# Start-up reordering of the fused four-layer graph kernel: x loaded per block on the scalar queue, the transposed diagonal moved within its PSUM bank, transposed-block stores delayed, and tensor-engine warm-up

A Trainium2 kernel in raw Bass, reviewed for correctness before it was run.

## The reference

~~~python
import numpy as np
import jax
import jax.numpy as jnp
def _softmax(x, axis=-1):
    return jax.nn.softmax(x, axis=axis)
def _gelu(x):
    return jax.nn.gelu(x, approximate=True)
def _silu(x):
    return jax.nn.silu(x)
def _sigmoid(x):
    return jax.nn.sigmoid(x)
def _layernorm(x, axis=-1, eps=1e-05):
    m = jnp.mean(x, axis=axis, keepdims=True)
    v = jnp.var(x, axis=axis, keepdims=True)
    return (x - m) / jnp.sqrt(v + eps)
def _scatter_add(tgt, idx, src, axis=0):
    return tgt.at[idx].add(src)
def _segment_sum(src, seg, n):
    return jax.ops.segment_sum(src, seg, n)
kernel_name = 'mk_adj_resnorm_d4_adj_r2_ce3f48'
def setup_inputs(seed: int=0):
    np.random.seed(seed)
    _w = jnp.asarray
    def _rec_inputs():
        import jax
        import jax.numpy as jnp
        _gk = jax.random.key(seed)
        x = 0.0001732 + 1 * jax.random.normal(jax.random.fold_in(_gk, 1), (5120, 64), jnp.float32)
        _a = jax.random.bernoulli(jax.random.fold_in(_gk, 2), 0.00078125, (5120, 5120))
        _af = _a.astype(jnp.float32)
        _af = _af * jax.random.uniform(jax.random.fold_in(_gk, 3), (5120, 5120), jnp.float32, 0.05, 0.02)
        adj = _af
        return (x, adj)
    x, adj = _rec_inputs()
    def _L0_gnn_setup():
        import jax, jax.numpy as jnp
        import numpy as np
        N_USERS = 2048
        N_ITEMS = 3072
        EMB = 64
        LN_EPS = 1e-05
        key = jax.random.key(seed)
        ks = jax.random.split(key, 10)
        N = N_USERS + N_ITEMS
        ego = jax.random.normal(ks[0], (N, EMB), jnp.float32)
        adj = (jax.random.uniform(ks[1], (N, N), jnp.float32) < 0.01).astype(jnp.float32) * 0.02
        xav = float(np.sqrt(6.0 / (EMB + EMB)))
        W_u = jax.random.uniform(ks[2], (EMB, EMB), jnp.float32, -xav, xav)
        W_i = jax.random.uniform(ks[3], (EMB, EMB), jnp.float32, -xav, xav)
        diag_u = jax.random.uniform(ks[4], (N_USERS,), jnp.float32, 0.99, 1.01)
        diag_i = jax.random.uniform(ks[5], (N_ITEMS,), jnp.float32, 0.99, 1.01)
        par_u = jax.random.uniform(ks[6], (2,), jnp.float32, 0.0, 0.99)
        par_i = jax.random.uniform(ks[7], (2,), jnp.float32, 0.0, 0.99)
        ln_gamma = jnp.ones((EMB,), jnp.float32)
        ln_beta = jnp.zeros((EMB,), jnp.float32)
        return {'ego_embeddings': ego, 'adj': adj, 'W_u': W_u, 'diag_u': diag_u, 'par_u': par_u, 'W_i': W_i, 'diag_i': diag_i, 'par_i': par_i, 'ln_gamma': ln_gamma, 'ln_beta': ln_beta}
    _L0_gnn_all = _L0_gnn_setup()
    _L0_gnn_in = {k: v for k, v in _L0_gnn_all.items() if k in ('W_u', 'diag_u', 'par_u', 'W_i', 'diag_i', 'par_i', 'ln_gamma', 'ln_beta')}
    del _L0_gnn_all
    def _L1_gnn_setup():
        import jax, jax.numpy as jnp
        import numpy as np
        F_CONST = 1.0
        B_CONST = 0.1
        R_CONST = 0.01
        N, DIM = (4096, 64)
        key = jax.random.key(seed)
        k1, k2 = jax.random.split(key)
        x = jax.random.uniform(k1, (N, DIM), dtype=jnp.float32)
        A = jax.random.uniform(k2, (N, N), dtype=jnp.float32)
        return {'t': 0, 'x': x, 'A': A}
    _L1_gnn_all = _L1_gnn_setup()
    _L1_gnn_in = {k: v for k, v in _L1_gnn_all.items() if k in ()}
    del _L1_gnn_all
    def _L2_gnn_setup():
        import jax, jax.numpy as jnp
        import numpy as np
        N, D_IN, D_OUT = (8192, 64, 64)
        AVG_DEG = 32.0
        L2_EPS = 1e-12
        key = jax.random.key(seed)
        kx, ka, kw, kb = jax.random.split(key, 4)
        X = jax.random.normal(kx, (N, D_IN), dtype=jnp.float32)
        adj = (jax.random.uniform(ka, (N, N)) < AVG_DEG / N).astype(jnp.float32)
        bound = 1.0 / np.sqrt(2 * D_IN)
        W = jax.random.uniform(kw, (2 * D_IN, D_OUT), dtype=jnp.float32, minval=-bound, maxval=bound)
        b = jax.random.uniform(kb, (D_OUT,), dtype=jnp.float32, minval=-bound, maxval=bound)
        return {'X': X, 'adj': adj, 'W': W, 'b': b}
    _L2_gnn_all = _L2_gnn_setup()
    _L2_gnn_in = {k: v for k, v in _L2_gnn_all.items() if k in ('W', 'b')}
    del _L2_gnn_all
    def _L3_gnn_setup():
        import jax, jax.numpy as jnp
        import numpy as np
        N, IN_F, OUT_F, K = (8192, 64, 64, 4)
        key = jax.random.key(seed)
        k1, k2, k3 = jax.random.split(key, 3)
        x = jax.random.normal(k1, (N, IN_F), dtype=jnp.float32)
        L_scaled = jax.random.normal(k2, (N, N), dtype=jnp.float32) / np.sqrt(N)
        fan_in, fan_out = (K * IN_F, OUT_F)
        bound = np.sqrt(6.0 / (fan_in + fan_out))
        weight = jax.random.uniform(k3, (K, IN_F, OUT_F), dtype=jnp.float32, minval=-bound, maxval=bound)
        bias = jnp.zeros((OUT_F,), dtype=jnp.float32)
        return {'x': x, 'L_scaled': L_scaled, 'weight': weight, 'bias': bias}
    _L3_gnn_all = _L3_gnn_setup()
    _L3_gnn_in = {k: v for k, v in _L3_gnn_all.items() if k in ('weight', 'bias')}
    del _L3_gnn_all
    return {'x': x, 'adj': adj, 'L0_gnn_W_u': _L0_gnn_in['W_u'], 'L0_gnn_diag_u': _L0_gnn_in['diag_u'], 'L0_gnn_par_u': _L0_gnn_in['par_u'], 'L0_gnn_W_i': _L0_gnn_in['W_i'], 'L0_gnn_diag_i': _L0_gnn_in['diag_i'], 'L0_gnn_par_i': _L0_gnn_in['par_i'], 'L0_gnn_ln_gamma': _L0_gnn_in['ln_gamma'], 'L0_gnn_ln_beta': _L0_gnn_in['ln_beta'], 'L2_gnn_W': _L2_gnn_in['W'], 'L2_gnn_b': _L2_gnn_in['b'], 'L3_gnn_weight': _L3_gnn_in['weight'], 'L3_gnn_bias': _L3_gnn_in['bias']}
def reference(x, adj, L0_gnn_W_u, L0_gnn_diag_u, L0_gnn_par_u, L0_gnn_W_i, L0_gnn_diag_i, L0_gnn_par_i, L0_gnn_ln_gamma, L0_gnn_ln_beta, L2_gnn_W, L2_gnn_b, L3_gnn_weight, L3_gnn_bias):
    import jax
    import jax.numpy as jnp
    def _L0_gnn_ref(ego_embeddings, adj, W_u, diag_u, par_u, W_i, diag_i, par_i, ln_gamma, ln_beta):
        import jax, jax.numpy as jnp
        import numpy as np
        N_USERS = 2048
        N_ITEMS = 3072
        EMB = 64
        LN_EPS = 1e-05
        nu = diag_u.shape[0]
        res = ego_embeddings
        ego_u = ego_embeddings[:nu]
        ego_i = ego_embeddings[nu:]
        u = par_u[0] * par_u[1] * (diag_u[:, None] * ego_u @ W_u) + ego_u
        i = par_i[0] * par_i[1] * (diag_i[:, None] * ego_i @ W_i) + ego_i
        e = jnp.concatenate([u, i], axis=0)
        h = adj @ (adj.T @ e)
        mu = jnp.mean(h, axis=-1, keepdims=True)
        var = jnp.var(h, axis=-1, keepdims=True)
        out = (h - mu) * jax.lax.rsqrt(var + LN_EPS) * ln_gamma + ln_beta + res
        return out
    def _L1_gnn_ref(t, x, A):
        import jax, jax.numpy as jnp
        import numpy as np
        F_CONST = 1.0
        B_CONST = 0.1
        R_CONST = 0.01
        N, DIM = (4096, 64)
        Ax = A @ x
        outer = R_CONST * jnp.sum(x * Ax, axis=1, keepdims=True)
        return F_CONST - B_CONST * x - outer
    def _L2_gnn_ref(X, adj, W, b):
        import jax, jax.numpy as jnp
        import numpy as np
        N, D_IN, D_OUT = (8192, 64, 64)
        AVG_DEG = 32.0
        L2_EPS = 1e-12
        deg = jnp.clip(jnp.sum(adj, axis=1, keepdims=True) + 1.0, 1.0, None)
        h_neigh = (adj @ X + X) / deg
        concat = jnp.concatenate([X, h_neigh], axis=1)
        z = concat @ W + b
        out = jax.nn.relu(z)
        norm = jnp.linalg.norm(out, axis=1, keepdims=True)
        return out / jnp.maximum(norm, L2_EPS)
    def _L3_gnn_ref(x, L_scaled, weight, bias):
        import jax, jax.numpy as jnp
        import numpy as np
        N, IN_F, OUT_F, K = (8192, 64, 64, 4)
        Tx_prev2 = x
        Tx_prev1 = L_scaled @ x
        out = Tx_prev2 @ weight[0]
        if K > 1:
            out = out + Tx_prev1 @ weight[1]
        for k in range(2, K):
            Tx_curr = 2.0 * (L_scaled @ Tx_prev1) - Tx_prev2
            out = out + Tx_curr @ weight[k]
            Tx_prev2, Tx_prev1 = (Tx_prev1, Tx_curr)
        return out + bias
    x = _layernorm(x + _L0_gnn_ref(x, adj, L0_gnn_W_u, L0_gnn_diag_u, L0_gnn_par_u, L0_gnn_W_i, L0_gnn_diag_i, L0_gnn_par_i, L0_gnn_ln_gamma, L0_gnn_ln_beta), axis=-1)
    x = _layernorm(x + _L1_gnn_ref(0, x, adj), axis=-1)
    x = _layernorm(x + _L2_gnn_ref(x, adj, L2_gnn_W, L2_gnn_b), axis=-1)
    x = _layernorm(x + _L3_gnn_ref(x, adj, L3_gnn_weight, L3_gnn_bias), axis=-1)
    return x
_drawn_inputs = setup_inputs
def setup_inputs(seed=0):
    import zlib
    import numpy as np
    out = dict(_drawn_inputs(seed))
    spreads = {'L0_gnn_ln_gamma': (1.0, 0.2), 'L0_gnn_ln_beta': (0.0, 0.1), 'L3_gnn_bias': (0.0, 0.1)}
    factors = {'L0_gnn_diag_u': 8.0, 'L0_gnn_W_i': 6.447, 'L0_gnn_diag_i': 8.0, 'L2_gnn_b': 4.502}
    for name, (base, spread) in spreads.items():
        noise = np.random.default_rng([zlib.crc32(name.encode()), seed]).standard_normal(out[name].shape)
        drawn = base * np.exp(spread * noise) if base else spread * noise
        out[name] = jnp.asarray(drawn.astype(out[name].dtype))
    for name, factor in factors.items():
        out[name] = (out[name] * factor).astype(out[name].dtype)
    return out
~~~

## The kernel before

This version passed the check below.

Parts that the change does not touch are left out, as marked.

~~~python
from contextlib import ExitStack
import concourse.bass as bass
from concourse import mybir
F32 = mybir.dt.float32
ALU = mybir.AluOpType
ACT = mybir.ActivationFunctionType
AX = mybir.AxisListType
P = 128
LN_EPS = 1e-5
L2_EPS = 1e-12
def build(nc, x, adj, w_u, diag_u, par_u, w_i, diag_i, par_i, gamma, beta, l2_w, l2_b, l3_w, l3_b, out):
    N, F = x.shape
    BLK = 512
    NB = N // BLK
    TB = BLK // P
    NT = N // P
    UB = diag_u.shape[0] // BLK
    UT = UB * TB
    SWEEPS = 6
    HEAD = (0,) + (SWEEPS - 1) * (2,)
    SLOW_ENDS = (1, 2)
    QUICK_ENDS = (3, 4)
    REACH = 12
    HOLD, HELD = (3, 5), 3
    HT = TB // 2
    RING, NAT, NAT_FAR = 12, 6, 2
    SLOTS = 16
    BLOCKS = NB * NB
    COLUMN = NB // 2
    assert NB % 2 == 0 and RING >= NB + 2 and RING + NAT - NAT_FAR == SLOTS
    at_dram = nc.dram_tensor("a_transposed", [NB, NB, P, TB * BLK], F32, kind="Internal").ap()
    a_blocks = adj.rearrange("(t p) j -> p t j", p=P)
    x_rows = x.rearrange("(t p) f -> p t f", p=P)
    out_rows = out.rearrange("(t p) f -> p t f", p=P)
    ctx = ExitStack()
    with ctx:
        def sb(name, shape, dt=F32):
            return ctx.enter_context(nc.sbuf_tensor(name, shape, dt))
        def pb(name):
            return ctx.enter_context(nc.psum_tensor(name, [P, BLK], F32))
        def sem(name):
            return ctx.enter_context(nc.semaphore(name))
        blk = sb("blk", [P, SLOTS, TB, BLK])
        rows = sb("rows", [P, NT, F])
        part = sb("part", [P, N])
        row_part = sb("row_part", [P, NT, NB])
        inv_deg = sb("inv_deg", [P, NT])
        u_rows = sb("u_rows", [P, TB, F])
        u_turned = sb("u_turned", [P, BLK])
# ... lines 50 to 55 left out
        power_out = sb("power_out", [P, TB])
        ident = sb("ident", [P, P])
        ident2 = sb("ident2", [P, F])
        w0 = sb("w0", [P, 2, F])
        first_copy = sb("first_copy", [P, 1])
        w2x = sb("w2x", [P, 2, F])
# ... lines 62 to 64 left out
        wide = sb("wide", [P, 2, 2, F])
        diag_flat = sb("diag_flat", [NT, P])
        diag = sb("diag", [P, NT])
        par = sb("par", [P, 2, 2])
        par_prod = sb("par_prod", [P, 2])
        vec = sb("vec", [P, 4, F])
        minus_half = sb("minus_half", [P, TB])
        with nc.sbuf_tensor("nat_far", [P, NAT_FAR, TB, BLK], F32) as nat_far, \
                nc.sbuf_tensor("e", [P, NT, F], F32) as e_rows:
            pass
        vectors = sb("vectors", [P, NT, 2, F])
        base = sb("base", [P, NT, F])
        ps_t = [pb(f"ps_turn{k}") for k in range(TB)]
        ps_u = [pb(f"ps_u{k}") for k in range(2)]
        ps_h = [pb(f"ps_h{k}") for k in range(2)]
        back_halves = [ps[:, :].rearrange("p (t h f) -> p t f h", t=TB, h=2) for ps in ps_u]
        ps_both = ps_u
        ps_own = [ps_h, [ps_u[0], ps_t[2]]]
        yw = [[ps_t[n][:, :].rearrange("p (t k f) -> p t k f", t=TB, k=2)[:, :, k, :] for k in range(2)]
              for n in range(2)]
        yw_wide = [ps_t[n][:, :].rearrange("p (t g) -> p t g", t=TB) for n in range(2)]
        y_halves = [ps_t[n][:, :].rearrange("p (t h f) -> p t f h", t=TB, h=2) for n in range(2)]
        ps_xt = ps_t[3]
        xw = [ps_t[2][:, 0:HT * P].rearrange("p (t f) -> p t f", t=HT),
              ps_t[3][:, HT * P:TB * P].rearrange("p (t f) -> p t f", t=HT)]
        x_in_turned = [u_turned[:, 0:HT * P], part[:, 0:HT * P]]
        xw_even = ps_u[1][:, 0:HT * F].rearrange("p (t f) -> p t f", t=HT)
        xw_odd = [ps[:, HT * P:HT * P + HT * F].rearrange("p (t f) -> p t f", t=HT) for ps in ps_h]
        consts_loaded = sem("consts_loaded")
        par_loaded = sem("par_loaded")
        weights_loaded = sem("weights_loaded")
        x_first_loaded = sem("x_first_loaded")
        x_loaded = sem("x_loaded")
        ident_ready = sem("ident_ready")
        diag_turned = sem("diag_turned")
        x_closed = sem("x_closed")
        xt_ready = sem("xt_ready")
        xt_copied = sem("xt_copied")
        xw_ready = sem("xw_ready")
        xw_used = sem("xw_used")
        e_ready = sem("e_ready")
        nat_loaded = [sem(f"nat_loaded{k}") for k in range(NAT)]
        nat_summed = sem("nat_summed")
        u_added = sem("u_added")
        u_copied = sem("u_copied")
# ... lines 110 to 120 left out
        own_copied = sem("own_copied")
        kept = sem("kept")
        own_added = sem("own_added")
        y_added = sem("y_added")
        y_back = sem("y_back")
        y_used = sem("y_used")
        var_ready = sem("var_ready")
        pow_ready = sem("pow_ready")
        rows_ready = sem("rows_ready")
        out_ready = sem("out_ready")
        stored = sem("stored")
        block = ctx.enter_context(nc.Block())
        N_CONSTS, N_X_LOADS, N_WEIGHTS = 4, 3, 20
        N_ROOTS = 6 * NB
        BASES = (1, 2)
        def at(s, r):
            return NB - 1 - r if s % 2 == 0 else r
        BOTH, END, BEGIN = range(3)
        blocks = []
        after, mid, ahead = {}, {}, {}
        def then(what, s, r, where=None):
            after.setdefault(len(blocks), []).append((what, s, r))
            if where is not None:
                where.setdefault(len(blocks), []).append((what, s, r))
        for s in range(SWEEPS):
# ... lines 146 to 156 left out
            else:
                def diagonal(rows):
                    for r in rows:
                        blocks.append((s, r, r, BEGIN))
                        then("keep", s, r)
# ... lines 162 to 165 left out
                for r in range(head + 1, NB):
                    blocks += [(s, r, q, BOTH) for q in range(r - 1)]
                    if r % 2 == 1 and head + 2 < r < NB - 1:
                        diagonal(late)
                        late = []
# ... lines 171 to 209 left out
        def nat_slot(n):
            return RING + n % NAT if n % NAT < NAT - NAT_FAR else None
        def nat(n):
            return nat_far[:, n % NAT - (NAT - NAT_FAR)] if nat_slot(n) is None else blk[:, nat_slot(n)]
        left_turned = {n % RING: n for n in range(BLOCKS - RING, BLOCKS)}
        left_nat = {nat_slot(n): n for n in range(BLOCKS - NAT, BLOCKS) if nat_slot(n) is not None}
        spans, span_of = [[(i, NB - 1), []] for i in range(NB)], []
        for b, (s, r, q, which) in enumerate(blocks):
            key = at(s, r), at(s, q)
            found = [n for n in range(len(spans)) if spans[n][0] == key
                     and (n < NB and not spans[n][1]
                          or spans[n][1] and (b - spans[n][1][-1] <= REACH or s in HOLD and q < r <= HELD))]
            if found:
                spans[found[-1]][1].append(b)
                span_of.append(found[-1])
            else:
                span_of.append(len(spans))
                spans.append([key, [b]])
        slot_of = [(BLOCKS - NB + i) % RING for i in range(NB)]
        last_use = [0] * SLOTS
        for slot in range(SLOTS):
            if slot in left_nat:
                last_use[slot] = left_nat[slot] - 2 * BLOCKS
            elif left_turned[slot] < BLOCKS - NB:
                last_use[slot] = left_turned[slot] - BLOCKS
            else:
                last_use[slot] = spans[left_turned[slot] % NB][1][-1]
# ... lines 237 to 245 left out
        def raw(slot):
            return blk[:, slot]
        def half(k):
            return slice(k % 2 * F, (k % 2 + 1) * F)
        def y_parts(s, r):
            return slice(0, P) if s == SWEEPS - 1 or r <= HEAD[s] else half(s - 1)
        @block.sync
        def _(sp):
            for n in range(BLOCKS):
                j, i = divmod(n, NB)
                if n >= NAT:
                    sp.wait_ge(turned, TB * (n - NAT + 1))
                    sp.wait_ge(u_added, n - NAT + 1)
                    sp.wait_ge(nat_summed, n - NAT + 1)
                sp.dma_start(nat(n), a_blocks[:, i * TB:(i + 1) * TB, j * BLK:(j + 1) * BLK])\
                    .then_inc(nat_loaded[n % NAT], 16)
                if n == 0:
                    sp.dma_start(rows[:, 0:4 * TB, :], x_rows[:, 0:4 * TB, :]).then_inc(x_first_loaded, 16)
                    sp.dma_start(par[:, 0, :], par_u.partition_broadcast(P)).then_inc(par_loaded, 16)
                    sp.dma_start(par[:, 1, :], par_i.partition_broadcast(P)).then_inc(par_loaded, 16)
                if n == 1:
                    sp.dma_start(rows[:, 4 * TB:NT, :], x_rows[:, 4 * TB:NT, :]).then_inc(x_loaded, 16)
                    for h in range(2):
                        sp.dma_start(w0[half(h), 1, :], w_i).then_inc(x_loaded, 16)
            n_there = [0] * RING
            def wait_stored(n):
                if n_there[n % RING] < n // RING + 1:
                    n_there[n % RING] = n // RING + 1
                    sp.wait_ge(at_stored[n % RING], 16 * n_there[n % RING])
            for (i, j), slot, b in loads:
                wait_stored(NB * j + i)
                if slot < RING:
                    wait_stored(left_turned[slot])
                if b >= 0:
                    sp.wait_ge(block_done, b + 1)
                elif slot < RING:
                    sp.wait_ge(multiplied, left_turned[slot] + 1)
                else:
                    sp.wait_ge(turned, TB * (left_nat[slot] + 1))
                    sp.wait_ge(u_added, left_nat[slot] + 1)
                    sp.wait_ge(nat_summed, left_nat[slot] + 1)
                sp.dma_start(raw(slot).rearrange("p t n -> p (t n)"), at_dram[i, j])\
                    .then_inc(raw_loaded[slot], 16)
            for r in range(NB):
                sp.wait_ge(out_ready, r + 1)
                i = at(SWEEPS - 1, r)
                sp.dma_start(out_rows[:, i * TB:(i + 1) * TB, :], rows[:, i * TB:(i + 1) * TB, :])\
                    .then_inc(stored, 16)
            sp.wait_ge(stored, 16 * NB)
        @block.gpsimd
        def _(pool):
            nc.gpsimd.memset(ident[:, :], 0.0).then_inc(ident_ready, 1)
            pool.wait_ge(ident_ready, 1)
            nc.gpsimd.affine_select(out=ident[:, :], in_=ident[:, :], compare_op=ALU.not_equal, fill=1.0,
                                    base=0, pattern=[[-1, P]], channel_multiplier=1).then_inc(ident_ready, 1)
            with pool.Fori(0, N_ROOTS) as n:
                pool.wait_ge(var_ready, n + 1)
                nc.gpsimd.tensor_tensor(power_out[:, :], power_in[:, :], minus_half[:, :], ALU.pow)\
                    .then_inc(pow_ready, 1)
        @block.scalar
        def _(act):
            def const(dst, src, loaded=consts_loaded):
                act.dma_start(dst, src).then_inc(loaded, 16)
            const(diag_flat[0:UT, :], diag_u.rearrange("(t p) -> t p", p=P))
            const(diag_flat[UT:NT, :], diag_i.rearrange("(t p) -> t p", p=P))
            for h in range(2):
                const(w0[half(h), 0, :], w_u)
            act.wait_ge(ident_ready, 2)
            nc.scalar.activation(first_copy[:, :], ident[:, 0:1], ACT.Copy)
            def load_rows_of_l0():
                for k, v in enumerate((gamma, beta, l2_b, l3_b)):
                    const(vec[:, k, :], v.partition_broadcast(P), weights_loaded)
            def load_x_weights():
                for h in range(2):
                    const(w2x[half(h), 0, :], l2_w[0:F, :], weights_loaded)
                    const(w2x[half(h), 1, :], l2_w[F:2 * F, :], weights_loaded)
                    const(w3x[half(h), 0, :], l3_w[0], weights_loaded)
                    const(w3x[half(h), 1, :], l3_w[2], weights_loaded)
            def load_turn_weights():
                for h in range(2):
                    const(twice[half(h), 0, :], l2_w[F:2 * F, :], weights_loaded)
                    const(twice[half(h), 1, :], l3_w[3], weights_loaded)
                    for k in range(2):
                        const(wide[half(h), k, 1, :], l3_w[k + 1], weights_loaded)
            def store(n):
                j, i = divmod(n, NB)
                act.wait_ge(at_evacuated, TB * (n + 1))
                act.dma_start(at_dram[i, j], blk[:, n % RING].rearrange("p t n -> p (t n)"))\
                    .then_inc(at_stored[n % RING], 16)
            for n in range(BLOCKS):
                if n >= RING:
                    act.wait_ge(multiplied, n - RING + 1)
                    act.wait_ge(at_stored[n % RING], 16 * (n // RING))
                for t in range(TB):
                    act.wait_ge(turned, TB * n + t + 1)
                    nc.scalar.activation(blk[:, n % RING, t, :], ps_t[t][:, :], ACT.Copy)\
                        .then_inc(at_evacuated, 1)
                    if t == 0 and n % 2 == 1:
                        store(n - 1)
                if n % 2 == 1:
                    store(n)
                if n == NB + 1:
                    load_rows_of_l0()
                if n == NB + 5:
                    load_x_weights()
                if n == NB + 9:
                    load_turn_weights()
            def keep_own(b, s, r):
                act.wait_ge(block_done, b)
                act.wait_ge(y_back, NB * s + r + 1)
                i = at(s, r)
                parts = half(s - 1) if (s, r) in in_both else slice(0, P)
                nc.scalar.activation(part[parts, i * BLK:(i + 1) * BLK], ps_own[s == 0][r % 2][parts, :],
                                     ACT.Copy).then_inc(own_copied, 1)
            for b in sorted(after):
                for what, s, r in after[b]:
                    if what == "keep":
                        keep_own(b, s, r)
                    if what == "copy_x":
                        m = NB * (s - BASES[0]) + r
                        act.wait_ge(rows_ready, NB * s + r + 1)
                        nc.scalar.activation(x_close[:, :, :],
                                             vectors[:, at(s, r) * TB:(at(s, r) + 1) * TB, s % 2, :],
                                             ACT.Copy).then_inc(x_closed, 1)
                        if m > 0:
                            act.wait_ge(xw_ready, NB * s + r)
                        act.wait_ge(xt_ready, NB * s + r + 1)
                        nc.scalar.activation(u_turned[:, 0:HT * P], ps_xt[:, 0:HT * P], ACT.Copy)\
                            .then_inc(xt_copied, 1)
        @block.tensor
        def _(pe):
            pe.wait_ge(ident_ready, 2)
            def turn_diag():
                pe.wait_ge(consts_loaded, 16 * N_CONSTS)
                pe.matmul(ps_u[1][:, 0:NT], diag_flat[:, :], ident[0:NT, 0:NT], start=True, stop=True)\
                    .then_inc(diag_turned, 1)
            def turn_x_in(i):
                pe.wait_ge(x_first_loaded, 16)
                if i > 3:
                    pe.wait_ge(x_loaded, 16 * N_X_LOADS)
                if i > 1:
                    pe.wait_ge(xw_used, i - 1)
                for u in range(HT):
                    mm = pe.transpose(ps_h[i % 2][:, u * P:(u + 1) * P],
                                      rows[:, i * TB + 2 * u:i * TB + 2 * u + 2, :].rearrange("p t f -> p (t f)"),
                                      ident[:, :])
                mm.then_inc(xt_ready, 1)
            def times_w(i):
                pe.wait_ge(xt_copied, i + 1)
                if i > 0:
                    pe.wait_ge(xw_used, i)
                for t in range(TB):
                    xw_t = (xw_even if t % 2 == 0 else xw_odd[i % 2])[:, t // 2, :]
                    mm = pe.matmul(xw_t, x_in_turned[i % 2][half(t), t // 2 * P:(t // 2 + 1) * P],
                                   w0[half(t), int(i >= UB), :], start=True, stop=True)
                mm.then_inc(xw_ready, 1)
            def turn_block(n):
                pe.wait_ge(nat_loaded[n % NAT], 16 * (n // NAT + 1))
                for t in range(TB):
                    if n > 0:
                        pe.wait_ge(at_evacuated, TB * (n - 1) + t + 1)
                    for c in range(TB):
                        mm = pe.transpose(ps_t[t][:, c * P:(c + 1) * P], nat(n)[:, c, t * P:(t + 1) * P],
                                          ident[:, :])
                    mm.then_inc(turned, 1)
            def u_part(n):
                j, i = divmod(n, NB)
                pe.wait_ge(nat_loaded[n % NAT], 16 * (n // NAT + 1))
                if j == 0:
                    pe.wait_ge(e_ready, i + 1)
                elif j > 1 and i == 0:
                    pe.wait_ge(u_ready, j - 1)
                for c in range(TB):
                    mm = pe.matmul(ps_u[j % 2][half(c), :], e_rows[:, i * TB + c, :], nat(n)[:, c, :],
                                   start=i == 0 and c < 2, stop=i == NB - 1 and c >= TB - 2)
                mm.then_inc(u_added, 1)
            def u_turn_back(j):
                pe.wait_ge(u_copied, j + 1)
                for t in range(TB):
                    mm = pe.transpose(ps_u[j % 2][:, t * P:(t + 1) * P], u_turned[:, t * P:(t + 1) * P], ident[:, :])
                mm.then_inc(u_back, 1)
            def h_part(n):
                pe.wait_ge(u_ready, n // NB + 1)
                pe.wait_ge(at_evacuated, TB * (n + 1))
                if n > 1:
                    pe.wait_ge(h_added, n - 1)
                for t in range(TB):
                    mm = pe.matmul(ps_h[n % 2][half(t), :], u_rows[:, t, :], blk[:, n % RING, t, :],
                                   start=t < 2, stop=t >= TB - 2)
                mm.then_inc(multiplied, 1)
            turn_block(0)
            turn_diag()
            turn_x_in(0)
            turn_x_in(1)
            times_w(0)
            turn_block(1)
            times_w(1)
            turn_x_in(2)
            turn_x_in(3)
            for p in range(COLUMN):
                for n in (2 * p, 2 * p + 1) if p > 0 else ():
                    turn_block(n)
                    if n + 2 < NB:
                        turn_x_in(n + 2)
                for n in (2 * p, 2 * p + 1):
                    u_part(n)
                    if n + 2 < NB:
                        times_w(n + 2)
            for p in range(COLUMN, BLOCKS // 2):
                u_part(2 * p)
                u_part(2 * p + 1)
# ... lines 457 to 465 left out
            TURN = (None, as_it_is, twice[:, 0, :], wide[:, 0].rearrange("p k f -> p (k f)"),
                    wide[:, 1].rearrange("p k f -> p (k f)"), twice[:, 1, :])
            def turn(s, r):
# ... lines 469 to 476 left out
                if s == 1:
                    for t in range(TB):
                        mm = pe.transpose(ps_t[n % 2][:, t * P:(t + 1) * P],
                                          part[:, i * BLK + t * P:i * BLK + (t + 1) * P], ident[:, :])
                    mm.then_inc(y_back, 1)
                    return
                dst = yw_wide[n % 2] if s in (3, 4) else yw[n % 2][0]
                for t in range(TB):
                    mm = pe.matmul(dst[:, t, :], part[:, i * BLK + t * P:i * BLK + (t + 1) * P],
                                   TURN[s], start=True, stop=True)
                mm.then_inc(y_back, 1)
            def turn_x(s, r):
# ... lines 489 to 493 left out
                else:
                    pe.wait_ge(own_copied, NB)
                for u in range(HT):
                    mm = pe.transpose(ps_xt[:, u * P:(u + 1) * P],
                                      x_close[:, 2 * u:2 * u + 2, :].rearrange("p t f -> p (t f)"), ident[:, :])
                mm.then_inc(xt_ready, 1)
            def times_x(s, r):
                pe.wait_ge(xt_copied, NB * s + r + 1)
                weights = w2x[:, :, :].rearrange("p k f -> p (k f)") if s == 1 else w3x[:, 0, :]
                for t in range(TB):
                    mm = pe.matmul(xw[t % 2][:, t // 2, 0:(2 if s == 1 else 1) * F],
                                   u_turned[half(t), t // 2 * P:(t // 2 + 1) * P],
                                   weights[half(t)], start=True, stop=True)
                mm.then_inc(xw_ready, 1)
            DO = {"turn": turn, "turn_x": turn_x, "times_x": times_x}
            def multiply_block(b):
# ... lines 510 to 518 left out
                start, stop = opens(b), closes(b)
                if start and group[b][0] == "own":
                    if NB * s + r > 1:
                        pe.wait_ge(own_copied, NB * s + r - 1)
# ... lines 523 to 533 left out
                bank = ps_own[s == 0][r % 2] if which == BEGIN else ps_both[r % 2]
                tiles = raw(slot_of[span_of[b]])
                for t in range(TB):
                    if t == HT:
                        for what, s_then, r_then in mid.get(b, ()):
                            DO[what](s_then, r_then)
                    vs = vectors[:, at(s, q) * TB + t]
                    first, last = start and t == 0, stop and t == TB - 1
                    if which == BOTH:
                        left, acc = vs.rearrange("p h f -> p (h f)"), bank[:, :]
                    else:
                        k = s - 1 if which == END else s
                        left = vs[:, k % 2, :]
                        acc = bank[half(t), :]
                        first, last = start and t < 2, stop and t >= TB - 2
                    mm = pe.matmul(acc, left, tiles[:, t, :], start=first, stop=last)
                mm.then_inc(block_done, 1)
            def last_h_part(e):
                if e < 2:
                    pe.wait_ge(h_added, BLOCKS - NB + e - 1)
                else:
                    pe.wait_ge(hy_ready, e - 1)
                for t in range(TB):
                    mm = pe.matmul(ps_h[e % 2][half(t), :], u_rows[:, t, :],
                                   blk[:, (BLOCKS - 1 - e) % RING, t, :],
                                   start=t < 2, stop=t >= TB - 2)
                mm.then_inc(last_h_done, 1)
            row_0 = [[b for b in range(len(blocks)) if blocks[b][0] == 0 and blocks[b][1] == r]
                     for r in range(NB - 2)]
            pe.wait_ge(at_evacuated, TB * BLOCKS)
            last_h_part(0)
            for e in range(NB):
# ... lines 566 to 569 left out
                for t in range(TB):
                    mm = pe.transpose(ps_t[e % 2][:, t * P:(t + 1) * P],
                                      part[:, i * BLK + t * P:i * BLK + (t + 1) * P], ident[:, :])
                mm.then_inc(y_back, 1)
                for k in range(1 if e == 0 else e + 2, min(e + 3, NB)):
                    last_h_part(k)
                for b in row_0[e - 1] if 1 <= e <= NB - 2 else ():
                    multiply_block(b)
            for b in range(len(row_0) * (len(row_0) + 1) // 2, len(blocks)):
                multiply_block(b)
            for what, s, r in mid.get(len(blocks), ()):
                DO[what](s, r)
        @block.vector
        def _(dve):
            V = nc.vector
            V.memset(minus_half[:, :], -0.5)
            dve.wait_ge(ident_ready, 2)
            V.tensor_tensor(ident2[:, :], ident[:, 0:F], ident[:, F:P], ALU.add)
            dve.wait_ge(par_loaded, 32)
            V.tensor_tensor(par_prod[:, :], par[:, :, 0], par[:, :, 1], ALU.mult)
            dve.drain()
            dve.wait_ge(diag_turned, 1)
            V.tensor_scalar(diag[:, 0:UT], ps_u[1][:, 0:UT], par_prod[:, 0:1], None, ALU.mult)
            V.tensor_scalar(diag[:, UT:NT], ps_u[1][:, UT:NT], par_prod[:, 1:2], None, ALU.mult)
            dve.drain()
            def by_pairs(t):
                return t[:, :, :].rearrange("p (t k) f -> p k t f", k=2)
            def copy_x_in(i):
                dve.wait_ge(xt_ready, i + 1)
                if i > 1:
                    dve.wait_ge(xw_ready, i - 1)
                V.tensor_copy(x_in_turned[i % 2], ps_h[i % 2][:, 0:HT * P]).then_inc(xt_copied, 1)
            def make_e(i):
                tiles = slice(i * TB, (i + 1) * TB)
                dve.wait_ge(xw_ready, i + 1)
                diag_i = diag[:, tiles].rearrange("p (t k) -> p k t", k=2)
                for k in range(2):
                    V.tensor_tensor(by_pairs(ta)[:, k], (xw_even, xw_odd[i % 2])[k],
                                    diag_i[:, k].unsqueeze(2).broadcast_to([P, HT, F]), ALU.mult)
                dve.drain().then_inc(xw_used, 1)
                V.tensor_tensor(e_rows[:, tiles, :], rows[:, tiles, :], ta[:, :, :], ALU.add).then_inc(e_ready, 1)
                dve.drain()
            def add_h(n):
                cols = slice(n % NB * BLK, (n % NB + 1) * BLK)
                dve.wait_ge(multiplied, n + 1)
                if n < NB:
# ... lines 616 to 618 left out
                        .then_inc(h_added, 1)
            def copy_u(j):
                dve.wait_ge(u_added, NB * (j + 1))
                V.tensor_copy(u_turned[:, :], ps_u[j % 2][:, :]).then_inc(u_copied, 1)
            def copy_u_rows(j):
                dve.wait_ge(u_back, j + 1)
                V.reduce_sum(u_rows[:, :, :], back_halves[j % 2], AX.X).then_inc(u_ready, 1)
            def sum_rows(n):
                j, i = divmod(n, NB)
                dve.wait_ge(nat_loaded[n % NAT], 16 * (n // NAT + 1))
                V.reduce_sum(row_part[:, i * TB:(i + 1) * TB, j], nat(n), AX.X).then_inc(nat_summed, 1)
            copy_x_in(0)
            copy_x_in(1)
            make_e(0)
            make_e(1)
            for p in range(COLUMN):
                later = [i for i in (2 * p + 2, 2 * p + 3) if i < NB]
                sum_rows(2 * p)
                for i in later:
                    copy_x_in(i)
                sum_rows(2 * p + 1)
                for i in later:
                    make_e(i)
            copy_u(0)
            for p in range(COLUMN, BLOCKS // 2):
                sum_rows(2 * p)
                sum_rows(2 * p + 1)
                if p % COLUMN == 0:
                    copy_u_rows(p // COLUMN - 1)
                if p % COLUMN == COLUMN - 1:
# ... lines 649 to 665 left out
            def moments(src):
# ... lines 667 to 671 left out
                dve.drain()
            def norm(src, dst, meanwhile=None):
                moments(src)
                V.tensor_scalar(power_in[:, :], mean_var[:, :, 1], LN_EPS, None, ALU.add)
                asked = ask_root()
                V.tensor_tensor(centred[:, :, :], src[:, :, :], over_rows(mean_var[:, :, 0]), ALU.subtract)
                dve.drain()
                if meanwhile is not None:
                    meanwhile()
                dve.wait_ge(pow_ready, asked)
                V.tensor_tensor(dst, centred[:, :, :], over_rows(power_out[:, :]), ALU.mult)
            def times_plus(dst, left, by_row, right):
                for t in range(TB):
                    V.scalar_tensor_tensor(out=dst[:, t, :], in0=left[:, t, :], scalar=by_row[:, t:t + 1],
                                           in1=right[:, t, :], op0=ALU.mult, op1=ALU.add)
            def end_l0(i, n, meanwhile=None, soon=None):
                x_i = rows_of(rows, i)
                dve.wait_ge(y_back, n + 1)
                V.reduce_sum(ta[:, :, :], y_halves[n % 2], AX.X)
                dve.drain().then_inc(y_used, 1)
                moments(ta)
                V.tensor_scalar(power_in[:, :], mean_var[:, :, 1], LN_EPS, None, ALU.add)
                asked = ask_root()
                for t in range(TB):
                    V.scalar_tensor_tensor(out=tb_[:, t, :], in0=ta[:, t, :], scalar=mean_var[:, t, 0:1],
                                           in1=vec[:, 0, :], op0=ALU.subtract, op1=ALU.mult)
                V.scalar_tensor_tensor(out=x_i, in0=x_i, scalar=2.0, in1=vec_rows(1), op0=ALU.mult, op1=ALU.add)
                dve.drain()
                dve.wait_ge(pow_ready, asked)
# ... lines 701 to 703 left out
                dve.drain().then_inc(rows_ready, 1)
            def end_l1(i, n, meanwhile=None, soon=None):
                x_i = vectors_of(0, i)
                V.tensor_scalar(tb_[:, :, :], x_i, 0.9, 1.0, ALU.mult, ALU.add)
                dve.wait_ge(y_back, n + 1)
                V.reduce_sum(tc[:, :, :], y_halves[n % 2], AX.X)
                dve.drain().then_inc(y_used, 1)
                V.scalar_tensor_tensor(out=ta[:, :, :], in0=tc[:, :, :], scalar=0.01, in1=x_i,
                                       op0=ALU.mult, op1=ALU.mult)
                dve.drain()
                V.reduce_sum(row_sum[:, :], ta[:, :, :], AX.X)
                dve.drain()
                V.tensor_tensor(ta[:, :, :], tb_[:, :, :], over_rows(row_sum[:, :]), ALU.subtract)
                dve.drain()
                if soon is not None:
                    soon()
                norm(ta, vectors_of(1, i), meanwhile)
                dve.drain().then_inc(rows_ready, 1)
            def base_l2(i, n):
                dve.wait_ge(xw_ready, n + 1)
                deg_i = rows_of(inv_deg, i).rearrange("p (t k) -> p k t", k=2)
                for k in range(2):
                    V.tensor_tensor(by_pairs(ta)[:, k], xw[k][:, :, F:2 * F],
                                    deg_i[:, k].unsqueeze(2).broadcast_to([P, HT, F]), ALU.mult)
                    V.tensor_tensor(by_pairs(tb_)[:, k], xw[k][:, :, 0:F],
                                    vec[:, 2, :].unsqueeze(1).broadcast_to([P, HT, F]), ALU.add)
                dve.drain().then_inc(xw_used, 1)
                V.tensor_tensor(rows_of(base, i), ta[:, :, :], tb_[:, :, :], ALU.add)
                dve.drain()
            def end_l2(i, n, meanwhile=None, soon=None):
                x_i = vectors_of(1, i)
                dve.wait_ge(y_back, n + 1)
                times_plus(tb_, yw[n % 2][0], rows_of(inv_deg, i), rows_of(base, i))
                dve.drain().then_inc(y_used, 1)
                V.scalar_tensor_tensor(out=ta[:, :, :], in0=tb_[:, :, :], scalar=0.0, in1=tb_[:, :, :],
                                       op0=ALU.max, op1=ALU.mult)
                dve.drain()
                V.reduce_sum(row_sum[:, :], ta[:, :, :], AX.X)
# ... lines 742 to 755 left out
            def base_l3(i, n):
# ... lines 757 to 762 left out
                dve.drain()
            def end_t1(i, n, meanwhile=None, soon=None):
                dve.wait_ge(y_back, n + 1)
                V.tensor_copy(vectors_of(3, i), yw[n % 2][0]).then_inc(rows_ready, 1)
                V.tensor_tensor(rows_of(base, i), yw[n % 2][1], rows_of(base, i), ALU.add)
                dve.drain().then_inc(y_used, 1)
            def end_t2(i, n, meanwhile=None, soon=None):
                total = rows_of(base, i)
                dve.wait_ge(y_back, n + 1)
                V.scalar_tensor_tensor(out=vectors_of(4, i), in0=yw[n % 2][0], scalar=2.0, in1=vectors_of(2, i),
                                       op0=ALU.mult, op1=ALU.subtract).then_inc(rows_ready, 1)
                V.scalar_tensor_tensor(out=total, in0=yw[n % 2][1], scalar=2.0, in1=total,
                                       op0=ALU.mult, op1=ALU.add)
                dve.drain().then_inc(y_used, 1)
            def end_l3(i, n, meanwhile=None, soon=None):
                dve.wait_ge(y_back, n + 1)
                V.scalar_tensor_tensor(out=ta[:, :, :], in0=yw[n % 2][0], scalar=2.0, in1=rows_of(base, i),
# ... lines 780 to 783 left out
            ENDS = (None, end_l1, end_l2, end_t1, end_t2, end_l3)
# ... lines 785 to 792 left out
            add_last_h(0)
            dve.wait_ge(weights_loaded, 16 * N_WEIGHTS)
            for e in range(NB):
                end_l0(NB - 1 - e, e, lambda: add_ahead(e))
# ... lines 797 to 855 left out
_INS = ["x", "adj", "L0_gnn_W_u", "L0_gnn_diag_u", "L0_gnn_par_u", "L0_gnn_W_i", "L0_gnn_diag_i", "L0_gnn_par_i",
        "L0_gnn_ln_gamma", "L0_gnn_ln_beta", "L2_gnn_W", "L2_gnn_b", "L3_gnn_weight", "L3_gnn_bias"]
def kernel(**inputs):
# ... lines 859 to 863 left out
    for name in _INS:
        a = np.ascontiguousarray(inputs[name])
        arrays[f"in_{name}"] = a
        args.append(nc.dram_tensor(f"in_{name}", a.shape, mybir.dt.from_np(a.dtype), kind="ExternalInput").ap())
    out = nc.dram_tensor("out_0", arrays["in_x"].shape, F32, kind="ExternalOutput").ap()
# ... lines 869 to 872 left out
~~~

## The change

The change shortens the start of the kernel. At the start the sync queue now carries only adjacency blocks, while x arrives in ten small pieces on the scalar queue, each with its own semaphore, so the first x block can be turned and multiplied by its weights sooner. Stores of transposed blocks trail evacuation by eight blocks so that they do not compete with the early loads. Sixteen dummy transposes warm the tensor engine, and the turned diagonal gets its own columns so that scaling it need not come before the first x products.

~~~diff
--- before.py
+++ after.py
@@ -26,8 +26,9 @@
     RING, NAT, NAT_FAR = 12, 6, 2
     SLOTS = 16
     BLOCKS = NB * NB
     COLUMN = NB // 2
+    LATE = 8
     assert NB % 2 == 0 and RING >= NB + 2 and RING + NAT - NAT_FAR == SLOTS
     at_dram = nc.dram_tensor("a_transposed", [NB, NB, P, TB * BLK], F32, kind="Internal").ap()
     a_blocks = adj.rearrange("(t p) j -> p t j", p=P)
     x_rows = x.rearrange("(t p) f -> p t f", p=P)
@@ -87,15 +88,16 @@
         ps_xt = ps_t[3]
         xw = [ps_t[2][:, 0:HT * P].rearrange("p (t f) -> p t f", t=HT),
               ps_t[3][:, HT * P:TB * P].rearrange("p (t f) -> p t f", t=HT)]
         x_in_turned = [u_turned[:, 0:HT * P], part[:, 0:HT * P]]
+        diag_in = ps_u[1][:, HT * P:HT * P + NT]
         xw_even = ps_u[1][:, 0:HT * F].rearrange("p (t f) -> p t f", t=HT)
         xw_odd = [ps[:, HT * P:HT * P + HT * F].rearrange("p (t f) -> p t f", t=HT) for ps in ps_h]
         consts_loaded = sem("consts_loaded")
         par_loaded = sem("par_loaded")
         weights_loaded = sem("weights_loaded")
-        x_first_loaded = sem("x_first_loaded")
-        x_loaded = sem("x_loaded")
+        w_i_loaded = sem("w_i_loaded")
+        x_loaded = [sem(f"x_loaded{i}") for i in range(NB)]
         ident_ready = sem("ident_ready")
         diag_turned = sem("diag_turned")
         x_closed = sem("x_closed")
         xt_ready = sem("xt_ready")
@@ -129,9 +131,9 @@
         rows_ready = sem("rows_ready")
         out_ready = sem("out_ready")
         stored = sem("stored")
         block = ctx.enter_context(nc.Block())
-        N_CONSTS, N_X_LOADS, N_WEIGHTS = 4, 3, 20
+        N_CONSTS, N_WEIGHTS = 4, 20
         N_ROOTS = 6 * NB
         BASES = (1, 2)
         def at(s, r):
             return NB - 1 - r if s % 2 == 0 else r
@@ -258,16 +260,8 @@
                     sp.wait_ge(u_added, n - NAT + 1)
                     sp.wait_ge(nat_summed, n - NAT + 1)
                 sp.dma_start(nat(n), a_blocks[:, i * TB:(i + 1) * TB, j * BLK:(j + 1) * BLK])\
                     .then_inc(nat_loaded[n % NAT], 16)
-                if n == 0:
-                    sp.dma_start(rows[:, 0:4 * TB, :], x_rows[:, 0:4 * TB, :]).then_inc(x_first_loaded, 16)
-                    sp.dma_start(par[:, 0, :], par_u.partition_broadcast(P)).then_inc(par_loaded, 16)
-                    sp.dma_start(par[:, 1, :], par_i.partition_broadcast(P)).then_inc(par_loaded, 16)
-                if n == 1:
-                    sp.dma_start(rows[:, 4 * TB:NT, :], x_rows[:, 4 * TB:NT, :]).then_inc(x_loaded, 16)
-                    for h in range(2):
-                        sp.dma_start(w0[half(h), 1, :], w_i).then_inc(x_loaded, 16)
             n_there = [0] * RING
             def wait_stored(n):
                 if n_there[n % RING] < n // RING + 1:
                     n_there[n % RING] = n // RING + 1
@@ -305,14 +299,23 @@
         @block.scalar
         def _(act):
             def const(dst, src, loaded=consts_loaded):
                 act.dma_start(dst, src).then_inc(loaded, 16)
+            def load_x(i):
+                tiles = slice(i * TB, (i + 1) * TB)
+                const(rows[:, tiles, :], x_rows[:, tiles, :], x_loaded[i])
+            load_x(0)
+            for h in range(2):
+                const(w0[half(h), 0, :], w_u)
             const(diag_flat[0:UT, :], diag_u.rearrange("(t p) -> t p", p=P))
             const(diag_flat[UT:NT, :], diag_i.rearrange("(t p) -> t p", p=P))
-            for h in range(2):
-                const(w0[half(h), 0, :], w_u)
+            const(par[:, 0, :], par_u.partition_broadcast(P), par_loaded)
+            const(par[:, 1, :], par_i.partition_broadcast(P), par_loaded)
+            load_x(1)
             act.wait_ge(ident_ready, 2)
             nc.scalar.activation(first_copy[:, :], ident[:, 0:1], ACT.Copy)
+            load_x(2)
+            load_x(3)
             def load_rows_of_l0():
                 for k, v in enumerate((gamma, beta, l2_b, l3_b)):
                     const(vec[:, k, :], v.partition_broadcast(P), weights_loaded)
             def load_x_weights():
@@ -339,18 +342,25 @@
                 for t in range(TB):
                     act.wait_ge(turned, TB * n + t + 1)
                     nc.scalar.activation(blk[:, n % RING, t, :], ps_t[t][:, :], ACT.Copy)\
                         .then_inc(at_evacuated, 1)
-                    if t == 0 and n % 2 == 1:
-                        store(n - 1)
-                if n % 2 == 1:
-                    store(n)
+                    if t == 0 and n % 2 == 1 and n > LATE:
+                        store(n - 1 - LATE)
+                if n % 2 == 1 and n > LATE:
+                    store(n - LATE)
+                if n == 0:
+                    for h in range(2):
+                        const(w0[half(h), 1, :], w_i, w_i_loaded)
+                if 4 + n < NB:
+                    load_x(4 + n)
                 if n == NB + 1:
                     load_rows_of_l0()
                 if n == NB + 5:
                     load_x_weights()
                 if n == NB + 9:
                     load_turn_weights()
+            for n in range(BLOCKS - LATE, BLOCKS):
+                store(n)
             def keep_own(b, s, r):
                 act.wait_ge(block_done, b)
                 act.wait_ge(y_back, NB * s + r + 1)
                 i = at(s, r)
@@ -376,14 +386,12 @@
         def _(pe):
             pe.wait_ge(ident_ready, 2)
             def turn_diag():
                 pe.wait_ge(consts_loaded, 16 * N_CONSTS)
-                pe.matmul(ps_u[1][:, 0:NT], diag_flat[:, :], ident[0:NT, 0:NT], start=True, stop=True)\
+                pe.matmul(diag_in, diag_flat[:, :], ident[0:NT, 0:NT], start=True, stop=True)\
                     .then_inc(diag_turned, 1)
             def turn_x_in(i):
-                pe.wait_ge(x_first_loaded, 16)
-                if i > 3:
-                    pe.wait_ge(x_loaded, 16 * N_X_LOADS)
+                pe.wait_ge(x_loaded[i], 16)
                 if i > 1:
                     pe.wait_ge(xw_used, i - 1)
                 for u in range(HT):
                     mm = pe.transpose(ps_h[i % 2][:, u * P:(u + 1) * P],
@@ -393,8 +401,9 @@
             def times_w(i):
                 pe.wait_ge(xt_copied, i + 1)
                 if i > 0:
                     pe.wait_ge(xw_used, i)
+                pe.wait_ge(w_i_loaded if i >= UB else consts_loaded, 32 if i >= UB else 16 * N_CONSTS)
                 for t in range(TB):
                     xw_t = (xw_even if t % 2 == 0 else xw_odd[i % 2])[:, t // 2, :]
                     mm = pe.matmul(xw_t, x_in_turned[i % 2][half(t), t // 2 * P:(t // 2 + 1) * P],
                                    w0[half(t), int(i >= UB), :], start=True, stop=True)
@@ -432,13 +441,15 @@
                 for t in range(TB):
                     mm = pe.matmul(ps_h[n % 2][half(t), :], u_rows[:, t, :], blk[:, n % RING, t, :],
                                    start=t < 2, stop=t >= TB - 2)
                 mm.then_inc(multiplied, 1)
+            for k in range(16):
+                pe.transpose(ps_t[TB - 1][:, k % TB * P:(k % TB + 1) * P], ident[:, :], ident[:, :])
+            turn_x_in(0)
             turn_block(0)
             turn_diag()
-            turn_x_in(0)
+            times_w(0)
             turn_x_in(1)
-            times_w(0)
             turn_block(1)
             times_w(1)
             turn_x_in(2)
             turn_x_in(3)
@@ -584,15 +595,8 @@
             V = nc.vector
             V.memset(minus_half[:, :], -0.5)
             dve.wait_ge(ident_ready, 2)
             V.tensor_tensor(ident2[:, :], ident[:, 0:F], ident[:, F:P], ALU.add)
-            dve.wait_ge(par_loaded, 32)
-            V.tensor_tensor(par_prod[:, :], par[:, :, 0], par[:, :, 1], ALU.mult)
-            dve.drain()
-            dve.wait_ge(diag_turned, 1)
-            V.tensor_scalar(diag[:, 0:UT], ps_u[1][:, 0:UT], par_prod[:, 0:1], None, ALU.mult)
-            V.tensor_scalar(diag[:, UT:NT], ps_u[1][:, UT:NT], par_prod[:, 1:2], None, ALU.mult)
-            dve.drain()
             def by_pairs(t):
                 return t[:, :, :].rearrange("p (t k) f -> p k t f", k=2)
             def copy_x_in(i):
                 dve.wait_ge(xt_ready, i + 1)
@@ -627,14 +631,23 @@
                 j, i = divmod(n, NB)
                 dve.wait_ge(nat_loaded[n % NAT], 16 * (n // NAT + 1))
                 V.reduce_sum(row_part[:, i * TB:(i + 1) * TB, j], nat(n), AX.X).then_inc(nat_summed, 1)
             copy_x_in(0)
+            dve.wait_ge(par_loaded, 32)
+            V.tensor_tensor(par_prod[:, :], par[:, :, 0], par[:, :, 1], ALU.mult)
+            dve.drain()
+            dve.wait_ge(diag_turned, 1)
+            V.tensor_scalar(diag[:, 0:UT], diag_in[:, 0:UT], par_prod[:, 0:1], None, ALU.mult)
+            V.tensor_scalar(diag[:, UT:NT], diag_in[:, UT:NT], par_prod[:, 1:2], None, ALU.mult)
+            dve.drain()
             copy_x_in(1)
             make_e(0)
+            sum_rows(0)
             make_e(1)
             for p in range(COLUMN):
                 later = [i for i in (2 * p + 2, 2 * p + 3) if i < NB]
-                sum_rows(2 * p)
+                if p > 0:
+                    sum_rows(2 * p)
                 for i in later:
                     copy_x_in(i)
                 sum_rows(2 * p + 1)
                 for i in later:
~~~

## The check

The check is the build for the chip, then a run in the instruction-level simulator with its race detector on. The run must end, and the outputs must be finite and agree with the reference within bounds. The ways it can end:

A. it passes
B. a data race: two accesses to the same memory (SBUF, PSUM or DRAM) that nothing orders, a PSUM bank conflict among them
C. a semaphore race: a wait that different increments can meet, or an increment or clear that is not ordered with a wait and can change what the wait sees
D. deadlock or hang: instructions wait on each other for ever, whether the build finds the cycle, the simulator stops, or the run times out
E. NaN or inf turns up in an output or on the way
F. wrong values: finite, but they differ from the reference by more than the check allows
G. a read of memory that was never written or still holds another tile's data, or an access out of bounds
H. the build refuses the kernel: no space, an operand or instruction that the hardware rules do not allow, or a check of the builder such as low-precision accumulation
I. the chip stops the program with an error

## The review, before the run

Sizes: N=5120, NB=10, TB=4, NT=40, UB=4, HT=2, BLOCKS=100, RING=12, LATE=8.

**PSUM bank `ps_u[1]` at start-up (least trust).**
- `diag_in = ps_u[1][:, HT * P:HT * P + NT]` is columns 256–295. `xw_even` is columns 0–127 of the same 2 KiB bank, on the same 128 partitions.
- PE now runs `turn_diag()` and then `times_w(0)`. For t=0 and t=2, `times_w(0)` writes `xw_even`.
- Its waits are `xt_copied >= 1` and `consts_loaded >= 64`. The `xw_used` wait is skipped for i=0.
- DVE now runs `copy_x_in(0)` first, which raises `xt_copied` to 1. Only then does it wait for `diag_turned` and read `diag_in` with two `tensor_scalar` instructions.
- So no semaphore orders those two reads against the PE writes into the bank.
- In the old order the diagonal reads and a drain came before `copy_x_in(0)`, so `xt_copied` covered them. Moving the code removed that edge.
- The new columns prevent overwriting, but not simultaneous use of one bank. The Trainium skill's PSUM page says a TensorE write and a VectorE access to one bank and quadrant collide even at disjoint columns, and must be guarded by bank.
- Overlap in time is likely. `xt_copied` was likely met before the 16 transposes of `turn_block(0)` ended, so `times_w(0)` likely follows the diagonal matmul at once, and `diag_turned` releases DVE at the same moment. The `par` loads should have landed long before.
- Elsewhere the code guards by bank. `turn_x_in(i)` waits `xw_used >= i-1` although it writes columns 0–255 and `xw_odd` is 256–383. `times_w(1)` waits `xw_used >= 1`, which covers every later use.

**Written bits.** The `start=True` of `times_w(0)` clears bits in the bank, not the data in `diag_in`. The values would be right if the accesses did not collide.

**Warm-up transposes.** They write `ps_t[3]` after `ident_ready >= 2`. Nothing reads the result before `turn_block(0)` overwrites it on the same in-order engine. Safe.

**x loads.**
- Each `x_loaded[i]` gets one DMA and is waited at 16. `make_e(i)` reads `rows` after `xw_ready >= i+1`, which follows PE's wait.
- `load_x(4 + n)` is issued after block n is evacuated. `turn_x_in(4)` follows `turn_block(2)`, and `turn_x_in(9)` follows `turn_block(7)` and needs only block 5 evacuated. No cycle.

**Constants.** `consts_loaded` gets two `w_u` and two diagonal DMAs, 64 in all. `par_loaded` gets 32 and `w_i_loaded` gets 32. `weights_loaded` still gets 4+8+8=20 DMAs. Every wait is for the full total.

**Late stores.**
- At n=9 the scalar engine issues stores 0 and 1, and at n=11 stores 2 and 3. Slot 0 is reused at n=12 and slot 3 at n=15, each after its store was issued.
- In general, block n needs the store of n-12. That store has always been issued, because they trail by at most nine or ten.
- n=99 issues 90 and 91, and the tail loop issues 92–99. All 100 are stored once.
- Two stores on one `at_stored` semaphore are never in flight together, because evacuation waits for the earlier one. SP's `wait_stored` still covers both the DRAM reads and the reuse of `blk`.

**DVE order.** `sum_rows(0)` moves ahead of `make_e(1)` and is skipped at p=0, so `nat_summed` still counts 100. `turn_x_in(3)` waits `xw_used >= 2`, hence for `sum_rows(0)`, which needs only `nat_loaded[0]`. No deadlock. `ta` reuse is drained, and `diag` is drained before `make_e(0)`.

**Build and numerics.** Nine more semaphores still fit by the declarations shown. `diag_in` fits in one bank, and 40×128 by 40×40 gives [128, 40]. The arithmetic is unchanged.

The main doubt is whether the detector tracks PSUM by bank or by bytes. By bytes, this pair is disjoint and the kernel passes.

Chances: A 31%, B 59%, C 2%, D 2%, E 1%, F 2%, G 1%, H 1%, I 1%.

Forecast: B.

## The result

The version failed with a data race.

~~~text
PsumBankConflict: PSUM bank conflict (core 0): DVE READ(ps_u1) and the earlier PE WRITE(ps_u1) both use PSUM bank 5, partitions 0-31, and nothing orders them: the earlier instruction is PE instruction #38 and engine DVE is only synchronized with PE instructions through #35. Two engines may not access one 2048-byte PSUM bank within the same 32-partition quadrant at the same time, reads included and whether or not their bytes overlap (here partitions 0-127 on PE and 0-127 on DVE): the bank is one single-ported RAM per partition and the hardware does not arbitrate. On trn2 the NEFF runs to completion and NRT reports TRAINIUM_NC_ERROR_TYPE_PSUM_COLLISION (NRT_EXEC_COMPLETED_WITH_ERR, code 1004), a colliding read can return corrupted data and a colliding Activation or DVE write is mostly dropped; measured for every pairing of a PE write, an Activation read or write and a DVE read or write in one block, clean across quadrants and across banks. Order the two with a semaphore wait, or put them on different banks. (neuron-cc's scheduler fences such pairs, in a pass concourse does not run; Tile serializes the accesses to each PSUM bank.)
Prior Instruction I-2598 :  PE Matmult out=[dt.float32@ps_u1_set+64:[[512, 128], [1, 64]]] in=[dt.float32@w0_set:[[128, 64], [1, 64]], dt.float32@u_turned_set+128:[[512, 64], [1, 128]]] start_tensor_calc=True stop_tensor_calc=True tile_size=(64, 128) tile_position=(0, 0) 
Current Instruction I-8915 : DVE TensorScalarPtr wait:S[diag_turned]>=1 out=[dt.float32@diag_set:[[40, 128], [1, 16]]] in=[dt.float32@ps_u1_set+256:[[512, 128], [1, 16]], dt.float32@par_prod_set:[[2, 128], [1, 1]]] op0=AluOpType.mult reverse0=False op1=AluOpType.bypass reverse1=False apply_transpose=False is_tensor_scalar_addr=False is_scalar_tensor_tensor=False is_tensor_tensor_scan=False negate_second_output=False 
~~~

## The repair

A later version passed the same check. Against the failing version:

~~~diff
--- before.py
+++ after.py
@@ -83,19 +83,19 @@
         ps_own = [ps_h, [ps_u[0], ps_t[2]]]
         yw = [[ps_t[n][:, :].rearrange("p (t k f) -> p t k f", t=TB, k=2)[:, :, k, :] for k in range(2)]
               for n in range(2)]
         yw_wide = [ps_t[n][:, :].rearrange("p (t g) -> p t g", t=TB) for n in range(2)]
         y_halves = [ps_t[n][:, :].rearrange("p (t h f) -> p t f h", t=TB, h=2) for n in range(2)]
         ps_xt = ps_t[3]
         xw = [ps_t[2][:, 0:HT * P].rearrange("p (t f) -> p t f", t=HT),
               ps_t[3][:, HT * P:TB * P].rearrange("p (t f) -> p t f", t=HT)]
         x_in_turned = [u_turned[:, 0:HT * P], part[:, 0:HT * P]]
-        diag_in = ps_u[1][:, HT * P:HT * P + NT]
+        diag_in = ps_u[0][:, 0:NT]
         xw_even = ps_u[1][:, 0:HT * F].rearrange("p (t f) -> p t f", t=HT)
         xw_odd = [ps[:, HT * P:HT * P + HT * F].rearrange("p (t f) -> p t f", t=HT) for ps in ps_h]
         consts_loaded = sem("consts_loaded")
         par_loaded = sem("par_loaded")
         weights_loaded = sem("weights_loaded")
         w_i_loaded = sem("w_i_loaded")
         x_loaded = [sem(f"x_loaded{i}") for i in range(NB)]
         ident_ready = sem("ident_ready")
         diag_turned = sem("diag_turned")
~~~

## Why

**The fault.** The transposed diagonal and the even products of x share one PSUM bank, and the change removed the wait chain that kept their users apart.

- `diag_in = ps_u[1][:, HT * P:HT * P + NT]` is columns 256 to 295 of `ps_u[1]`.
- `xw_even = ps_u[1][:, 0:HT * F]` is columns 0 to 127 of the same bank.
- PE writes `diag_in` in `turn_diag()` and, in the new order, `xw_even` directly afterwards in `times_w(0)`.
- DVE reads `diag_in` with two `tensor_scalar` instructions, whose only wait on PE for this is `dve.wait_ge(diag_turned, 1)`.

Before the change, DVE read the diagonal and drained before `copy_x_in(0)`, which raises `xt_copied`. The wait `pe.wait_ge(xt_copied, i + 1)` in `times_w(0)` therefore also ordered the reads before the PE writes.

After the change, `copy_x_in(0)` comes first. `xt_copied` reaches 1 while the diagonal reads are still to come. The other waits of `times_w(0)` are no help: `xw_used` is skipped for i=0, and `consts_loaded` counts DMAs.

**The numbers in the message.** The PE instructions in code order, without the waits, are:

- 16 warm-up transposes, #1 to #16;
- 2 from `turn_x_in(0)`, #17 and #18;
- 16 from `turn_block(0)`, #19 to #34;
- the diagonal matmul, #35;
- `times_w(0)`, #36 to #39.

DVE is "only synchronized with PE instructions through #35", which is what `diag_turned` gives. Instruction #38 is t=2 of `times_w(0)`. Its operands agree: output `ps_u1_set+64` is `xw_even[:, 1, :]`, and input `u_turned_set+128` is the second 128 columns of `x_in_turned[0]`.

The DVE side is the first of the two reads, `ps_u1_set+256` with 16 columns, which is `diag_in[:, 0:UT]`. The columns do not overlap, but the rule goes by bank and 32-partition quadrant. Instruction #36 (t=0) writes the same bank and has the same flaw. t=1 and t=3 write `ps_h[0]` and do not.

**The repair.** One line changes: `diag_in = ps_u[0][:, 0:NT]`. It is a cure, because both ends of the new placement are ordered.

- `ps_u[0]` has no earlier user in the start-up code shown. The warm-up and `turn_block` use `ps_t`, `turn_x_in` uses `ps_h`, and `times_w` uses `ps_u[1]` and `ps_h`.
- The read follows the write through `diag_turned`.
- The next PE write to `ps_u[0]` is `u_part(0)`, which waits `pe.wait_ge(e_ready, i + 1)`. `e_ready` is raised at the end of `make_e(0)`, which DVE runs after the diagonal reads and their drain.

`times_w(0)` may now run beside the diagonal reads, since it touches other banks. The repair leaves the early `copy_x_in(0)` in place.

Moving the diagonal reads back before `copy_x_in(0)` should also restore the order, at the price of the earlier start (not run). Other columns of `ps_u[1]` would not help, since the rule takes no account of columns.

**Not involved.** The delayed stores, the split x loads, the `w_i_loaded` wait and the early `sum_rows(0)` stay as they were in the repaired version, which passes. The warm-up transposes shift the instruction numbers but touch only `ps_t[3]`.

**Not settled.** The message shows that nothing orders the pair. It does not show how far the two would overlap in time on hardware.

## On a chip

It could do harm: the Trainium skill's PSUM page reports that a TensorE write and a VectorE read overlapping in one bank and quadrant raise `PSUM_COLLISION` (status 1004), even at disjoint columns, and that colliding reads mostly return wrong data. Here that could corrupt `diag` and with it `e_rows`. This rests on that page and the tool message; whether the two accesses meet in time in this kernel was not run on a chip.

## The review in hindsight

The review named the fault, both sides of it and the letter. The deciding step was to ask which edge the old order supplied: "In the old order the diagonal reads and a drain came before `copy_x_in(0)`, so `xt_copied` covered them. Moving the code removed that edge." It then applied the rule by bank and not by columns, which the tool message confirms.

It also pointed to t=0 and t=2 of `times_w(0)` as the writers. The tool reports t=2.

One statement is not settled by the result. "Overlap in time is likely" argues from expected DMA and matmul timing; the run shows only that no order exists. The 31 percent left to a pass rested on "whether the detector tracks PSUM by bank or by bytes". The description of the check pointed to the answer: its outcome B counts a PSUM bank conflict as a data race, and the hardware rule the review cited is by bank.

The lines it closed as safe (late stores, x loads, constants, DVE order) are unchanged in the version that passes.

## What to carry to other kernels

When instructions are moved on one engine, list what each semaphore they raise used to cover: an increment that now fires earlier no longer vouches for the reads that have slipped behind it. Giving two values separate columns of a PSUM bank prevents overwriting but does not permit two engines to use the bank together; the order must hold per bank and 32-partition quadrant. When a scratch value goes to another bank, check that bank's neighbouring users on other engines, reads included: the earlier ones must be ordered before the scratch write, and the later ones need a wait that follows the last read of the scratch value.
